# A change to a kernel

A Trainium2 kernel in raw Bass. Each change is traced through the code before it is run; then its result is given, and at the end why.

## The inputs

From the reference program:

~~~python
kernel_name = 'mk_adj_resnorm_d2_adj_r2_9e34f1'
~~~

The reference program's inputs, by name, type and shape:

~~~text
x: float32 [4096, 256]
adj: float32 [4096, 4096]
L0_gnn_Wks: float32 [8, 256, 64]
L0_gnn_Wqs: float32 [8, 256, 64]
L0_gnn_Wvs: float32 [8, 256, 64]
L0_gnn_Wo: float32 [8, 64, 256]
L1_gnn_W_neigh: float32 [256, 256]
L1_gnn_b_neigh: float32 [256]
L1_gnn_W_self: float32 [256, 256]
L1_gnn_b_self: float32 [256]
~~~

## The kernel

This version passes the check below. Parts that the changes do not touch are left out, as marked.

~~~python
from contextlib import ExitStack
import concourse.bass as bass
from concourse import mybir
P = 128
CHUNK = 1024
SUB = 512
LN_EPS = 1e-5
DEG_EPS = 1e-5
MASK_VAL = 1e16
IDENTITY_BIAS = 0.01
LOWEST = -3.0e38
ALU = mybir.AluOpType
ACT = mybir.ActivationFunctionType
AX = mybir.AxisListType
F32 = mybir.dt.float32
F16 = mybir.dt.float16
def gnn_two_layers(nc, x, adj, Wks, Wqs, Wvs, Wo, W_neigh, b_neigh, W_self, b_self, out):
    N, D = x.shape
    H, _, KD = Wks.shape
    T = N // P
    DC = D // P
    NC = N // CHUNK
# ... lines 23 to 27 left out
    Q_HEADS = (3, 4, 7)
    assert 2 * KD == P and D == 2 * P and NC == 4 and NS == 8 and H == 8
    scratch = nc.dram_tensor("x_plus_attention", [N, D], F32, kind="Internal").ap()
    with ExitStack() as ctx:
        def sb(name, shape, dt):
            return ctx.enter_context(nc.sbuf_tensor(name, shape, dt))
        def sem(name):
            return ctx.enter_context(nc.semaphore(name))
# ... lines 36 to 38 left out
        mask = sb("mask", [P, 2, N], F32)
# ... lines 40 to 42 left out
        wq = sb("wq", [P, DC, H, KD], F32)
        wreg = sb("wreg", [P, H, D], F32)
        x_tile = sb("x_tile", [P, D], F32)
        xT_tile = sb("xT_tile", [P, DC, P], F32)
        y_tile = sb("y_tile", [P, D], F32)
# ... lines 48 to 51 left out
        ident = sb("ident", [P, P], F32)
        y_stat = sb("y_stat", [P, 6], F32)
        y_mean_var = sb("y_mean_var", [P, 2], F32)
        mean_var = sb("mean_var", [P, T, 2], F32)
        chunk_max = sb("chunk_max", [P, 2, NC], F32)
        neg_max = sb("neg_max", [P, 2], F32)
        chunk_sum = sb("chunk_sum", [P, 2, NC], F32)
        row_sum = sb("row_sum", [P, 1], F32)
        inv_sum = sb("inv_sum", [P, 1], F32)
        landing, addmask = mask[:, 0, :], mask[:, 1, :]
        vflat = vstack[:, :, :, :].rearrange("p h t k -> p (h t k)")
        x_all = vflat[:, 0:2 * T * D].bitcast(F32).rearrange("p (t d) -> p t d", d=D)
        k_pair = vflat[:, 2 * T * D:2 * T * D + 4 * N].rearrange(
            "p (i s n) -> p i s n", i=2, s=2)
        xT_all = prob
        wflat = wreg[:, :, :].rearrange("p h d -> p (h d)")
        wk = wflat[:, 0:DC * H * KD].rearrange("p (c h k) -> p c h k", c=DC, h=H)
        wv = wflat[:, DC * H * KD:2 * DC * H * KD].rearrange("p (c h k) -> p c h k", c=DC, h=H)
# ... lines 70 to 76 stand in the diff
        def carve(first, *shape):
            n = 1
            for s in shape:
                n *= s
# ... lines 81 to 95 stand in the diff
        inv_deg = [carve(5956 + i, 1) for i in range(2)]
        stats1 = [carve(5960 + 8 * i, 6) for i in range(2)]
        mean_var1 = [carve(5976 + 2 * i, 2) for i in range(2)]
        std1 = [carve(5980 + i, 1) for i in range(2)]
# ... lines 100 to 105 stand in the diff
        turn_ps = [banks[:, 4 + i, :] for i in range(3)]
        av_ps = banks[:, 7, 0:2 * P]
        def bank_of(h, use):
            before = sum(q < h for q in Q_HEADS)
            late = int(h in Q_HEADS)
            place = {"project": 4, "queries": 5}.get(use)
            if place is None:
                place = use if use < 4 else use + 1 + late
            return turn_ps[((NS + 1) * h + before + place) % 3]
        assert (H * (NS + 1) + len(Q_HEADS)) % 3 == 0
        x_loaded = [sem(f"x_loaded_{i}") for i in range(4)]
        wkv_loaded, wq_loaded, wo_loaded = sem("wkv_loaded"), sem("wq_loaded"), sem("wo_loaded")
        xtile_loaded, adj_loaded, y_stored = sem("xtile_loaded"), sem("adj_loaded"), sem("y_stored")
        const_ready, const_step = sem("const_ready"), sem("const_step")
        xT_filled, xT_emptied = sem("xT_filled"), sem("xT_emptied")
        kv_filled, kv_hi, kv_lo = sem("kv_filled"), sem("kv_hi"), sem("kv_lo")
        k_spread = [sem(f"k_spread_{i}") for i in range(2)]
        q_spread = [sem(f"q_spread_{i}") for i in range(2)]
        scores_ready, masked_ready, neg_max_ready = (
            sem("scores_ready"), sem("masked_ready"), sem("neg_max_ready"))
        exp_ready, transposed = sem("exp_ready"), sem("transposed")
        hi_ready, lo_ready, av_done = sem("hi_ready"), sem("lo_ready"), sem("av_done")
        parts_ready, head_ready, projected, y_added = (
            sem("parts_ready"), sem("head_ready"), sem("projected"), sem("y_added"))
        sum_ready, inv_ready = sem("sum_ready"), sem("inv_ready")
        xT_made, xT_ready = sem("xT_made"), sem("xT_ready")
        q_made, q_hi_ready, q_lo_ready = sem("q_made"), sem("q_hi_ready"), sem("q_lo_ready")
        pool_step, mask_ready = sem("pool_step"), sem("mask_ready")
        y_loaded = [sem(f"y_loaded_{i}") for i in range(4)]
        y_last_loaded, w1_loaded = sem("y_last_loaded"), sem("w1_loaded")
        adj1_loaded = [sem(f"adj1_loaded_{i}") for i in range(2)]
        out_stored = [sem(f"out_stored_{i}") for i in range(2)]
        mv_kept = sem("mv_kept")
# ... lines 139 to 155 stand in the diff
        scratch_rows = scratch.rearrange("(t p) d -> t p d", p=P)
        out_rows = out.rearrange("(t p) d -> t p d", p=P)
        block = ctx.enter_context(nc.Block())
        def wait_apart(eng, semaphore, value):
            eng.wait_ge(semaphore, value)
            eng.nop(nofuse=True)
        @block.sync
        def _(sp):
            for i in range(4):
                sp.dma_start(x_all[:, i * T // 4:(i + 1) * T // 4, :],
                             x[i * N // 4:(i + 1) * N // 4, :].rearrange("(t p) d -> p t d", p=P)
                             ).then_inc(x_loaded[i], 16)
            for c in range(DC):
                sp.dma_start(wk[:, c], Wks[:, c * P:(c + 1) * P, :].rearrange("h p k -> p h k")
                             ).then_inc(wkv_loaded, 16)
                sp.dma_start(wv[:, c], Wvs[:, c * P:(c + 1) * P, :].rearrange("h p k -> p h k")
                             ).then_inc(wkv_loaded, 16)
                sp.dma_start(wq[:, c], Wqs[:, c * P:(c + 1) * P, :].rearrange("h p k -> p h k")
                             ).then_inc(wq_loaded, 16)
            sp.dma_start(x_tile[:, :], x_rows[0]).then_inc(xtile_loaded, 16)
            sp.dma_start(landing, adj_rows[0]).then_inc(adj_loaded, 16)
            def spread_q(t, part):
                sp.wait_ge(q_lo_ready, 2 * t + part + 1)
                even = slice(part * HH, (part + 1) * HH, 2)
                odd = slice(part * HH + 1, (part + 1) * HH, 2)
                for q in (q_hi, q_lo):
                    for half in range(2):
                        sp.dma_start(q[half * KD:(half + 1) * KD, odd, :], q[KD:P, even, :]
                                     ).then_inc(q_spread[part], 16)
                sp.wait_ge(q_spread[part], 96 * t + 64)
                for q in (q_hi, q_lo):
                    sp.dma_start(q[KD:P, even, :], q[0:KD, even, :]).then_inc(q_spread[part], 16)
            for part in range(2):
                spread_q(0, part)
            for j in range(H // 2):
                for s, ready in enumerate((kv_hi, kv_lo)):
                    sp.wait_ge(ready, (j + 1) * NS)
                    for e in range(2):
                        sp.dma_start(kstack[s * KD:(s + 1) * KD, 2 * j + e, :],
                                     k_pair[e * KD:(e + 1) * KD, j % 2, s, :]).then_inc(k_spread[j % 2], 16)
            sp.wait_ge(kv_filled, H // 2 * NS + T)
            for half in range(2):
                sp.dma_start(wreg[half * KD:(half + 1) * KD], Wo.rearrange("h k o -> k h o")
                             ).then_inc(wo_loaded, 16)
            def next_tile(t):
                sp.wait_ge(mask_ready, t * NC + NC)
                sp.dma_start(landing, adj_rows[t + 1]).then_inc(adj_loaded, 16)
            def store_tile(t):
                sp.wait_ge(y_added, t * H + H)
                sp.dma_start(scratch_rows[t], y_tile[:, :]).then_inc(y_stored, 16)
            def next_x(t):
                sp.wait_ge(y_added, t * H + 1)
                sp.dma_start(x_tile[:, :], x_rows[t + 1]).then_inc(xtile_loaded, 16)
# ... lines 209 to 214 left out
            with sp.Fori(1, T - 1) as t:
# ... lines 216 to 220 left out
            sp.wait_ge(transposed, (T * H - 1) * NS)
            for i, (w, b) in enumerate(((W_self, b_self), (W_neigh, b_neigh))):
                sp.dma_start(w_raw[i], w.rearrange("(c p) f -> p c f", p=P)).then_inc(w1_loaded, 16)
                sp.dma_start(bias_bc[i], b.rearrange("(a f) -> a f", a=1).broadcast_to([P, D])
                             ).then_inc(w1_loaded, 16)
            sp.wait_ge(scores_ready, T * H * NC)
            sp.wait_ge(y_stored, 16 * (T - 1))
            for i in range(4):
                a, b = i * T // 4, min((i + 1) * T // 4, T - 1)
                sp.dma_start(h32[:, a:b, :], scratch[a * P:b * P, :].rearrange("(t p) d -> p t d", p=P)
                             ).then_inc(y_loaded[i], 16)
            sp.wait_ge(mask_ready, T * NC)
            sp.dma_start(mask[:, 0, :], adj_rows[0]).then_inc(adj1_loaded[0], 16)
            store_tile(T - 1)
            sp.wait_ge(y_stored, 16 * T)
            sp.dma_start(h32[:, T - 1, :], scratch_rows[T - 1]).then_inc(y_last_loaded, 16)
            sp.wait_ge(masked_ready, T * H * NC)
# ... lines 238 to 244 stand in the diff
                    sp.wait_ge(out_ready, 2 * t2 + i + 1)
                    sp.dma_start(out_rows[2 * t2 + i], o_tile[i]).then_inc(out_stored[i], 16)
            next_adj(0)
            with sp.Fori(1, T // 2 - 1) as t2:
                next_adj(t2)
                store_out(t2 - 1)
            store_out(T // 2 - 2)
            store_out(T // 2 - 1)
            for i in range(2):
                sp.wait_ge(out_stored[i], 16 * (T // 2))
        @block.gpsimd
        def _(pool):
            pool.memset(ident[:, :], 0.0).then_inc(const_step, 1)
            pool.wait_ge(const_step, 1)
            pool.affine_select(out=ident[:, :], in_=ident[:, :], compare_op=ALU.not_equal, fill=1.0,
                               base=0, pattern=[[-1, P]], channel_multiplier=1).then_inc(const_ready, 1)
            pool.wait_ge(const_ready, 1)
            POOL_STEPS = NC + 5
            def prepare_mask(t, c):
                cols = slice(c * CHUNK, (c + 1) * CHUNK)
                if c == 0:
                    wait_apart(pool, adj_loaded, 16 * t + 16)
                pool.tensor_scalar(landing[:, cols], landing[:, cols], -1.0, None, ALU.add
                                   ).then_inc(pool_step, 1)
            def mask_diagonal(t):
                base = POOL_STEPS * t + NC
                here = bass.ds(t * P, P)
                pool.wait_ge(pool_step, base)
                pool.tensor_copy(diag[:, :], mask[:, 0, here]).then_inc(pool_step, 1)
                wait_apart(pool, pool_step, base + 1)
                pool.tensor_scalar(diag_pos[:, :], diag[:, :], 0.0, IDENTITY_BIAS / MASK_VAL,
                                   ALU.max, ALU.add).then_inc(pool_step, 1)
                pool.wait_ge(pool_step, base + 2)
                pool.tensor_tensor(diag_pos[:, :], diag_pos[:, :], ident[:, :], ALU.mult
# ... lines 279 to 282 left out
                pool.tensor_tensor(mask[:, 0, here], diag[:, :], diag_pos[:, :], ALU.add
                                   ).then_inc(pool_step, 1)
            def write_mask(t, c):
                if c == 0:
                    wait_apart(pool, pool_step, POOL_STEPS * (t + 1))
                cols = slice(c * CHUNK, (c + 1) * CHUNK)
                pool.tensor_scalar(addmask[:, cols], landing[:, cols], MASK_VAL, None, ALU.mult
                                   ).then_inc(mask_ready, 1)
            for c in range(NC):
# ... lines 292 to 295 left out
            with pool.Fori(0, T - 1) as t:
# ... lines 297 to 299 left out
                for c in range(NC):
                    wait_apart(pool, masked_ready, (t * H + H - 1) * NC + c + 1)
                    write_mask(t + 1, c)
        @block.tensor
        def _(pe):
            def make_xT(t):
                bank = bank_of(Q_HEADS[0], "queries")
                pe.wait_ge(xtile_loaded, 16 * t + 16)
                for c in range(DC):
                    mm = pe.transpose(bank[:, c * P:(c + 1) * P], x_tile[:, c * P:(c + 1) * P], ident[:, :])
                mm.then_inc(xT_made, 1)
            def make_q(t, part):
                bank = bank_of(Q_HEADS[1 + part], "queries")
                pe.wait_ge(xT_ready, t + 1)
                for j in range(HH // 2):
                    h = part * HH + 2 * j
                    for c in range(DC):
                        mm = pe.matmul(bank[:, j * P:(j + 1) * P],
# ... lines 318 to 320 left out
                mm.then_inc(q_made, 1)
            pe.wait_ge(const_ready, 1)
            for n in range(DC * T // BS):
# ... lines 324 to 327 left out
                for b in range(BS):
                    blk = n * BS + b
                    mm = pe.transpose(banks[:, n % 8, b * P:(b + 1) * P],
                                      x_all[:, blk % T, (blk // T) * P:(blk // T + 1) * P], ident[:, :])
                mm.then_inc(xT_filled, 1)
            pe.wait_ge(xT_emptied, DC * T // BS)
            pe.wait_ge(wq_loaded, 16 * DC)
# ... lines 335 to 338 left out
            pe.wait_ge(wkv_loaded, 16 * 2 * DC)
            n = 0
            for j in range(H // 2):
                for m in range(NS):
                    if n >= 8:
                        pe.wait_ge(kv_lo, n - 7)
                    for c in range(DC):
                        mm = pe.matmul(banks[:, n % 8, :],
# ... lines 347 to 349 left out
                    mm.then_inc(kv_filled, 1)
                    n += 1
            for t in range(T):
                pe.wait_ge(kv_lo, n - 7)
                for c in range(DC):
                    mm = pe.matmul(banks[:, n % 8, :], xT_all[:, c, t * P:(t + 1) * P],
                                   wv[:, c].rearrange("p h k -> p (h k)"),
                                   start=(c == 0), stop=(c == DC - 1))
                mm.then_inc(kv_filled, 1)
# ... lines 359 to 362 left out
            def scores(g, h, c, t):
                if c == 0 and h % HH == 0:
                    pe.wait_ge(q_spread[h // HH], 96 * (t + 1))
                if not (isinstance(g, int) and g == 0 and c < 2):
                    pe.wait_ge(masked_ready, g * NC + c - 1)
                for part, q in enumerate((q_hi, q_lo)):
                    for b in range(CHUNK // SUB):
                        mm = pe.matmul(score_ps[c % 2][:, b, :], q[:, h, :],
                                       kstack[:, h, c * CHUNK + b * SUB:c * CHUNK + (b + 1) * SUB],
                                       start=(part == 0), stop=(part == 1), skip_group_check=True)
                mm.then_inc(scores_ready, 1)
            def turn(g, h, s):
                if s % 2 == 0:
                    pe.wait_ge(exp_ready, g * NC + s // 2 + 1)
                bank = bank_of(h, s)
                for b in range(BS):
                    m = s * BS + b
                    mm = pe.transpose(bank[:, b * P:(b + 1) * P], prob[:, h % 2, m * P:(m + 1) * P],
                                      ident[:, :])
                mm.then_inc(transposed, 1)
            def values(g, h, s):
                pe.wait_ge(lo_ready, g * NS + s + 1)
                for b in range(BS):
                    m = s * BS + b
                    mm = pe.matmul(av_ps, vstack[:, h, m, :],
                                   probT[:, s % NPT, b].rearrange("p s q -> p (s q)"),
                                   start=(m == 0), stop=(m == T - 1))
                mm.then_inc(av_done, 1)
            def project(g, h):
                pe.wait_ge(head_ready, g + 1)
                mm = pe.matmul(bank_of((h + 1) % H, "project")[:, 0:D], head_out[:, :], wreg[:, h, :],
                               start=True, stop=True)
                mm.then_inc(projected, 1)
# ... lines 396 to 398 left out
            def tile(t, first=False, last=False):
                for h in range(H):
# ... lines 401 to 403 left out
                    before = not (first and h == 0)
# ... lines 405 to 419 left out
                    if before:
                        pe.wait_ge(parts_ready, g)
                    values(g, h, 0)
                    values(g, h, 1)
                    if before:
                        project(g - 1, ph)
# ... lines 426 to 428 left out
                    if late:
                        if not last:
# ... lines 431 to 436 left out
                    values(g, h, 2)
                    if late:
                        pe.wait_ge(y_added, g)
# ... lines 440 to 444 left out
                    values(g, h, 3)
                    if not late:
                        if before:
                            pe.wait_ge(y_added, g)
                    elif not last:
# ... lines 450 to 452 left out
                            pe.wait_ge(q_lo_ready, 2 * t + 2 + Q_HEADS.index(h))
                    turn(g, h, 6)
                    values(g, h, 4)
                    turn(g, h, 7)
                    nh2, nt2 = (h + 2, t) if h < H - 2 else (h + 2 - H, t + 1)
                    if not (last and h >= H - 2):
                        scores(g + 2, nh2, 0, nt2)
                    values(g, h, 5)
            tile(0, first=True)
# ... lines 462 to 471 stand in the diff
                    for o in range(2):
# ... lines 473 to 479 stand in the diff
                    if t >= 2:
                        pe.wait_ge(hT_ready, t - 1)
                    for c in range(DC):
                        mm = pe.transpose(banks[:, 2 + t % 2, c * P:(c + 1) * P],
                                          h32[:, t, c * P:(c + 1) * P], ident[:, :])
                    mm.then_inc(hT_made, 1)
# ... lines 486 to 500 stand in the diff
                for b in range(8):
                    m = 8 * k + b
                    mm = pe.transpose(bank[:, b * P:(b + 1) * P], adj16[i][:, m * P:(m + 1) * P],
                                      ident16[:, :])
                mm.then_inc(adjT_made, 1)
            def aggregate(t, i, k):
                pe.wait_ge(adjT_by_act if k % 2 == 0 else adjT_by_dve, 2 * t + k // 2 + 1)
# ... lines 508 to 555 stand in the diff
                act.wait_ge(xT_filled, n + 1)
                blk = n * BS
                act.activation(xT_all[:, blk // T, (blk % T) * P:(blk % T + BS) * P], banks[:, n % 8, :],
                               ACT.Copy).then_inc(xT_emptied, 1)
            def copy_xT(t):
                act.wait_ge(xT_made, t + 1)
                act.activation(xT_tile[:, :, :].rearrange("p c q -> p (c q)"),
                               bank_of(Q_HEADS[0], "queries")[:, 0:D], ACT.Copy).then_inc(xT_ready, 1)
            def high_q(t, part):
                act.wait_ge(q_made, 2 * t + part + 1)
                act.activation(q_hi[:, part * HH:(part + 1) * HH:2, :],
                               bank_of(Q_HEADS[1 + part], "queries")[:, 0:2 * P].rearrange(
                                   "p (j q) -> p j q", j=2), ACT.Copy, scale=SCALE).then_inc(q_hi_ready, 1)
# ... lines 569 to 572 left out
            for j in range(H // 2):
                for m in range(NS):
# ... lines 575 to 577 left out
                    act.activation(k_pair[:, j % 2, 0, m * SUB:(m + 1) * SUB], banks[:, n % 8, :], ACT.Copy
# ... lines 579 to 582 left out
            for t in range(T):
                act.wait_ge(kv_filled, n + 1)
                act.activation(vstack[:, :, t, 0:KD], banks[:, n % 8, :].rearrange("p (h k) -> p h k", h=H),
                               ACT.Copy).then_inc(kv_hi, 1)
                n += 1
            def exps(g, h, c):
                if c == 0:
                    act.wait_ge(neg_max_ready, g + 1)
                cols = prob[:, h % 2, c * CHUNK:(c + 1) * CHUNK]
                act.activation(cols, cols, ACT.Exp, bias=neg_max[:, h % 2:h % 2 + 1],
                               accum_out=chunk_sum[:, h % 2, c:c + 1]).then_inc(exp_ready, 1)
            def high(g, h, s):
                act.wait_ge(transposed, g * NS + s + 1)
                act.activation(probT[:, s % NPT, :, 0, :], bank_of(h, s).rearrange("p (b q) -> p b q", b=BS),
                               ACT.Copy).then_inc(hi_ready, 1)
            def take_parts(g):
                act.wait_ge(av_done, g * NS + NS)
                act.activation(head_parts[:, :, :].rearrange("p s q -> p (s q)"), av_ps, ACT.Copy
                               ).then_inc(parts_ready, 1)
            exps(0, 0, 0)
            def tile(t, first=False, last=False):
                for h in range(H):
# ... lines 605 to 608 left out
                    if not (first and h == 0):
                        take_parts(g - 1)
# ... lines 611 to 614 left out
                    if h in Q_HEADS and not last:
                        if h == Q_HEADS[0]:
                            copy_xT(t + 1)
                        else:
                            high_q(t + 1, Q_HEADS.index(h) - 1)
                    high(g, h, 4)
                    high(g, h, 5)
                    high(g, h, 6)
                    if not (last and h == H - 1):
                        exps(g + 1, h + 1, 0)
                    high(g, h, 7)
            tile(0, first=True)
# ... lines 627 to 653 stand in the diff
                act.wait_ge(adjT_made, 4 * t + k + 1)
                if not (isinstance(t, int) and t < 2):
                    act.wait_ge(agg_done, t - 1)
                act.activation(adjT[i][:, 8 * k * P:8 * (k + 1) * P], banks[:, k, :].bitcast(F16), ACT.Copy
                               ).then_inc(adjT_by_act, 1)
            def scale_low(t, i):
                act.wait_ge(agg_done, t + 1)
# ... lines 661 to 677 stand in the diff
                    more = not (last and i == 1)
                    before = not (first and i == 0)
                    if before:
# ... lines 681 to 688 stand in the diff
                        convert(t + 2, i, t2 + 1)
                    if before:
                        deviation(t - 1, 1 - i)
            pair(0, first=True)
            with act.Fori(1, T // 2 - 1) as t2:
# ... lines 694 to 700 stand in the diff
            def low_q(t, part):
                dve.wait_ge(q_hi_ready, 2 * t + part + 1)
                even = slice(part * HH, (part + 1) * HH, 2)
                dve.scalar_tensor_tensor(out=q_lo[:, even, :],
                                         in0=bank_of(Q_HEADS[1 + part], "queries")[:, 0:2 * P].rearrange(
                                             "p (j q) -> p j q", j=2), scalar=SCALE, in1=q_hi[:, even, :],
                                         op0=ALU.mult, op1=ALU.subtract).then_inc(q_lo_ready, 1)
            low_q(0, 0)
            low_q(0, 1)
            n = 0
            for j in range(H // 2):
                for m in range(NS):
                    dve.wait_ge(kv_hi, n + 1)
                    cols = slice(m * SUB, (m + 1) * SUB)
                    dve.tensor_tensor(k_pair[:, j % 2, 1, cols], banks[:, n % 8, :], k_pair[:, j % 2, 0, cols],
                                      ALU.subtract).then_inc(kv_lo, 1)
                    n += 1
            for t in range(T):
                dve.wait_ge(kv_hi, n + 1)
                dve.tensor_tensor(vstack[:, :, t, KD:P], banks[:, n % 8, :].rearrange("p (h k) -> p h k", h=H),
                                  vstack[:, :, t, 0:KD], ALU.subtract).then_inc(kv_lo, 1)
                n += 1
            def y_stats(t):
                dve.wait_ge(y_added, t * H + H)
                dve.bn_stats(y_stat[:, :], y_tile[:, :]).then_inc(stats_ready, 1)
            def y_aggr(t):
                wait_apart(dve, stats_ready, t + 1)
                dve.bn_aggr(y_mean_var[:, :], y_stat[:, :]).then_inc(mv_ready, 1)
            def y_keep(t):
                wait_apart(dve, mv_ready, t + 1)
                dve.tensor_copy(mean_var[:, bass.ds(t, 1), :].rearrange("p t s -> p (t s)"), y_mean_var[:, :]
                                ).then_inc(mv_kept, 1)
            def add_mask(g, h, c, t):
                if h == 0:
                    wait_apart(dve, mask_ready, t * NC + c + 1)
                wait_apart(dve, scores_ready, g * NC + c + 1)
                cols = slice(c * CHUNK, (c + 1) * CHUNK)
                dve.tensor_tensor_reduce(prob[:, h % 2, cols],
                                         score_ps[c % 2].rearrange("p b n -> p (b n)"), addmask[:, cols],
                                         1.0, LOWEST, ALU.add, ALU.max,
                                         chunk_max[:, h % 2, c:c + 1]).then_inc(masked_ready, 1)
            def max_of_row(g, h):
                dve.wait_ge(masked_ready, g * NC + NC)
                dve.tensor_reduce(neg_max[:, h % 2:h % 2 + 1], chunk_max[:, h % 2, :], AX.X, ALU.max,
                                  negate=True).then_inc(neg_max_ready, 1)
            def low(g, h, s):
                dve.wait_ge(hi_ready, g * NS + s + 1)
                dve.tensor_tensor(probT[:, s % NPT, :, 1, :], bank_of(h, s).rearrange("p (b q) -> p b q", b=BS),
                                  probT[:, s % NPT, :, 0, :], ALU.subtract).then_inc(lo_ready, 1)
            def add_parts(g):
                dve.wait_ge(parts_ready, g + 1)
                dve.tensor_tensor(head_out[:, :], head_parts[:, 0, :], head_parts[:, 1, :], ALU.add
                                  ).then_inc(head_ready, 1)
            def sum_row(g, h):
                dve.wait_ge(exp_ready, g * NC + NC)
                dve.tensor_reduce(row_sum[:, :], chunk_sum[:, h % 2, :], AX.X, ALU.add).then_inc(sum_ready, 1)
            def invert_sum(g):
                dve.wait_ge(sum_ready, g + 1)
                dve.reciprocal(inv_sum[:, :], row_sum[:, :]).then_inc(inv_ready, 1)
            def add_head(g, h, t):
                dve.wait_ge(projected, g + 1)
                dve.wait_ge(inv_ready, g + 1)
                if h > 0:
                    dve.wait_ge(y_added, g)
                else:
                    dve.wait_ge(xtile_loaded, 16 * t + 16)
                    if not (isinstance(t, int) and t == 0):
                        dve.wait_ge(y_stored, 16 * t)
                dve.scalar_tensor_tensor(out=y_tile[:, :], in0=bank_of((h + 1) % H, "project")[:, 0:D],
                                         scalar=inv_sum[:, 0:1],
                                         in1=x_tile[:, :] if h == 0 else y_tile[:, :],
                                         op0=ALU.mult, op1=ALU.add).then_inc(y_added, 1)
            for c in range(NC):
                add_mask(0, 0, c, 0)
            max_of_row(0, 0)
            def tile(t, first=False, last=False):
                for h in range(H):
                    g = t * H + h
                    ahead = not (last and h == H - 1)
# ... lines 780 to 784 left out
                    if not (first and h == 0):
                        add_parts(g - 1)
# ... lines 787 to 790 left out
                    if h in Q_HEADS:
                        add_head(g - 1, (h - 1) % H, t)
                    if ahead:
                        add_mask(g + 1, nh, 2, nt)
                    if h not in Q_HEADS and not (first and h == 0):
                        add_head(g - 1, (h - 1) % H, t)
                    sum_row(g, h)
                    if h in Q_HEADS[1:] and not last:
                        low_q(t + 1, Q_HEADS.index(h) - 1)
                    if not first and h == 0:
                        y_stats(t - 1)
                    low(g, h, 4)
                    if not first and h == 0:
                        y_aggr(t - 1)
                    invert_sum(g)
                    if ahead:
                        add_mask(g + 1, nh, 3, nt)
                        max_of_row(g + 1, nh)
                    low(g, h, 5)
                    if not first and h == 0:
                        y_keep(t - 1)
                    low(g, h, 6)
                    low(g, h, 7)
            tile(0, first=True)
# ... lines 815 to 854 stand in the diff
            def empty_adj(t, i, k):
                dve.wait_ge(adjT_made, 4 * t + k + 1)
                if not (isinstance(t, int) and t < 2):
                    dve.wait_ge(agg_done, t - 1)
                dve.tensor_copy(adjT[i][:, 8 * k * P:8 * (k + 1) * P], banks[:, k, :].bitcast(F16)
# ... lines 860 to 870 stand in the diff
                dve.wait_ge(z_step, 4 * t + 2)
                dve.bn_stats(stats1[i], z[i]).then_inc(z_step, 1)
                wait_apart(dve, z_step, 4 * t + 3)
                dve.bn_aggr(mean_var1[i], stats1[i]).then_inc(z_step, 1)
# ... lines 875 to 881 stand in the diff
                                  ALU.subtract, ALU.mult).then_inc(out_ready, 1)
            degree(0, 0)
            empty_adj(0, 0, 1)
            empty_adj(0, 0, 3)
            def pair(t2, first=False, last=False):
                for i in range(2):
                    t = 2 * t2 + i
                    more = not (last and i == 1)
                    if not (first and i == 0):
                        neighbours(t - 1, 1 - i)
                    if more:
# ... lines 893 to 895 left out
                    if not (first and i == 0):
                        add_and_relu(t - 1, 1 - i)
                        normalise(t - 1, 1 - i, t2 - 1 + i)
            pair(0, first=True)
            with dve.Fori(1, T // 2 - 1) as t2:
                pair(t2)
            pair(T // 2 - 1, last=True)
# ... lines 903 to 926 left out
~~~

## The check

Each version is built for the chip and then run in the instruction-level simulator with its race detector on. The run must end, and the outputs must be finite and agree with the reference within bounds. A version can fail by a data race, a semaphore race, a deadlock, NaN or inf, wrong values, a read of memory that it has not written, or a refusal by the build. The simulator fills memory that was never written with NaN and refuses most reads of bytes that still belong to an earlier tile.

## Change 1, to the kernel above

~~~diff
--- before.py
+++ after.py
@@ -70,7 +70,7 @@
         kflat = kstack[:, :, :].rearrange("p h n -> p (h n)")
         h32 = kflat[:, 0:2 * T * D].bitcast(F32).rearrange("p (t d) -> p t d", d=D)
         self_term = kflat[:, 2 * T * D:4 * T * D].bitcast(F32).rearrange("p (t d) -> p t d", d=D)
-        hsplit = vflat[:, 0:2 * T * D].rearrange("p (t s d) -> p t s d", t=T, s=2)
+        gsplit = vflat[:, 0:2 * T * D].rearrange("p (t s d) -> p t s d", t=T, s=2)
         adj16 = [vflat[:, 2 * T * D + i * N:2 * T * D + (i + 1) * N] for i in range(2)]
         adjT = [vflat[:, 2 * T * D + (2 + i) * N:2 * T * D + (3 + i) * N] for i in range(2)]
         pflat = prob[:, :, :].rearrange("p a n -> p (a n)")
@@ -81,15 +81,14 @@
             v = pflat[:, first:first + n]
             return v if len(shape) == 1 else v.rearrange("p (a b) -> p a b", a=shape[0])
         w_raw = [carve(0, 2, D), carve(512, 2, D)]
-        wT = [carve(1024, DC, D), carve(1536, DC, D)]
+        wT = carve(1024, DC, 2 * D)
         bias_bc = [carve(2048, D), carve(2304, D)]
         bias_sum = carve(2560, D)
         hT = [carve(2816 + i * D, DC, P) for i in range(2)]
         std_all = carve(3328, T)
         inv_std_all = carve(3360, T)
         agg_lo = [carve(3392 + i * D, D) for i in range(2)]
-        h_neigh = [carve(3904 + i * D, D) for i in range(2)]
-        hnT = [carve(4416 + i * D, DC, P) for i in range(2)]
+        neigh = [carve(3904 + i * D, D) for i in range(2)]
         z = [carve(4928 + i * D, D) for i in range(2)]
         o_tile = [carve(5440 + i * D, D) for i in range(2)]
         deg = [carve(5952 + i, 1) for i in range(2)]
@@ -100,6 +99,7 @@
         inv_std1 = [carve(5984 + i, 1) for i in range(2)]
         eps_col = carve(5988, 1)
         deg_raw = [carve(5990 + i, 1) for i in range(2)]
+        deg_part = [carve(5992 + NC * i, NC) for i in range(2)]
         ident16 = carve(6016, P // 2).bitcast(F16)
         banks = ctx.enter_context(nc.psum_tensor("banks", [P, 8, 512], F32))
         score_ps = [banks[:, 2 * i:2 * i + 2, :] for i in range(2)]
@@ -139,17 +139,15 @@
         stats_ready, mv_ready, std_ready, inv_std_ready, normed = (
             sem("stats_ready"), sem("mv_ready"), sem("std_ready"), sem("inv_std_ready"), sem("normed"))
         eps_ready, bias_ready, ident16_ready = sem("eps_ready"), sem("bias_ready"), sem("ident16_ready")
-        h_hi_ready, h_lo_ready = sem("h_hi_ready"), sem("h_lo_ready")
+        g_hi_ready, g_lo_ready = sem("g_hi_ready"), sem("g_lo_ready")
         wT_made, wT_ready = sem("wT_made"), sem("wT_ready")
-        hT_made, hT_ready, self_made, self_ready = (
-            sem("hT_made"), sem("hT_ready"), sem("self_made"), sem("self_ready"))
+        hT_made, hT_ready, linear_made, self_ready = (
+            sem("hT_made"), sem("hT_ready"), sem("linear_made"), sem("self_ready"))
         adj16_ready, adjT_made, adjT_by_act, adjT_by_dve = (
             sem("adj16_ready"), sem("adjT_made"), sem("adjT_by_act"), sem("adjT_by_dve"))
-        agg_done, agg_lo_ready, deg_ready, inv_deg_ready, h_neigh_ready = (
-            sem("agg_done"), sem("agg_lo_ready"), sem("deg_ready"), sem("inv_deg_ready"),
-            sem("h_neigh_ready"))
-        hnT_made, hnT_ready, lin_done, z_step = (
-            sem("hnT_made"), sem("hnT_ready"), sem("lin_done"), sem("z_step"))
+        agg_done, agg_lo_ready, deg_part_ready, deg_raw_ready, inv_deg_ready, neigh_ready, z_step = (
+            sem("agg_done"), sem("agg_lo_ready"), sem("deg_part_ready"), sem("deg_raw_ready"),
+            sem("inv_deg_ready"), sem("neigh_ready"), sem("z_step"))
         std1_ready, out_ready = sem("std1_ready"), sem("out_ready")
         adj_rows = adj.rearrange("(t p) m -> t p m", p=P)
         x_rows = x.rearrange("(t p) d -> t p d", p=P)
@@ -238,7 +236,10 @@
             sp.dma_start(mask[:, 1, :], adj_rows[1]).then_inc(adj1_loaded[1], 16)
             def next_adj(t2):
                 for i in range(2):
-                    sp.wait_ge(adj16_ready, 2 * t2 + i + 1)
+                    if isinstance(t2, int) and t2 == 0:
+                        sp.wait_ge(deg_part_ready, NC * (i + 1))
+                    else:
+                        sp.wait_ge(adj16_ready, 2 * t2 + i - 1)
                     sp.dma_start(mask[:, i, :], adj_rows[2 * t2 + i + 2]).then_inc(adj1_loaded[i], 16)
             def store_out(t2):
                 for i in range(2):
@@ -462,10 +463,7 @@
             with pe.Fori(1, T - 1) as t:
                 tile(t)
             tile(T - 1, last=True)
-            values(T * H - 1, H - 1, 6)
-            values(T * H - 1, H - 1, 7)
-            project(T * H - 1, H - 1)
-            pe.wait_ge(y_added, T * H)
+            pe.wait_ge(masked_ready, T * H * NC)
             pe.wait_ge(w1_loaded, 64)
             for i in range(2):
                 for c in range(DC):
@@ -473,7 +471,11 @@
                         mm = pe.transpose(banks[:, i, c * D + o * P:c * D + (o + 1) * P],
                                           w_raw[i][:, o, c * P:(c + 1) * P], ident[:, :])
                 mm.then_inc(wT_made, 1)
+            values(T * H - 1, H - 1, 6)
+            values(T * H - 1, H - 1, 7)
+            project(T * H - 1, H - 1)
             pe.wait_ge(wT_ready, 2)
+            pe.wait_ge(y_added, T * H)
             for t in range(T + 1):
                 if t < T:
                     pe.wait_ge(normed, t + 1)
@@ -486,15 +488,18 @@
                 if t >= 1:
                     u = t - 1
                     pe.wait_ge(hT_ready, u + 1)
-                    if u >= 2:
-                        pe.wait_ge(self_ready, u - 1)
+                    if u >= 4:
+                        pe.wait_ge(g_lo_ready, u - 3)
                     for c in range(DC):
-                        mm = pe.matmul(banks[:, 4 + u % 2, 0:D], hT[u % 2][:, c, :], wT[0][:, c, :],
+                        mm = pe.matmul(banks[:, 4 + u % 4, :], hT[u % 2][:, c, :], wT[:, c, :],
                                        start=(c == 0), stop=(c == DC - 1))
-                    mm.then_inc(self_made, 1)
+                    mm.then_inc(linear_made, 1)
             def turn_adj(t, i, k):
                 if k == 0:
-                    pe.wait_ge(adj16_ready, t + 1)
+                    if isinstance(t, int) and t < 2:
+                        pe.wait_ge(deg_part_ready, NC * (t + 1))
+                    else:
+                        pe.wait_ge(adj16_ready, t - 1)
                 if not (isinstance(t, int) and t == 0):
                     pe.wait_ge(adjT_by_act if k % 2 == 0 else adjT_by_dve, 2 * t + k // 2 - 1)
                 bank = banks[:, k, :].bitcast(F16)
@@ -508,48 +513,28 @@
                 for b in range(8):
                     m = 8 * k + b
                     mm = pe.matmul(banks[:, 4 + i, :], adjT[i][:, m * P:(m + 1) * P],
-                                   hsplit[:, m].rearrange("p s d -> p (s d)"),
+                                   gsplit[:, m].rearrange("p s d -> p (s d)"),
                                    start=(m == 0), stop=(m == T - 1))
                 if k == 3:
                     mm.then_inc(agg_done, 1)
-            def turn_neigh(t, i):
-                pe.wait_ge(h_neigh_ready, t + 1)
-                for c in range(DC):
-                    mm = pe.transpose(banks[:, 6, c * P:(c + 1) * P], h_neigh[i][:, c * P:(c + 1) * P],
-                                      ident[:, :])
-                mm.then_inc(hnT_made, 1)
-            def linear(t, i):
-                pe.wait_ge(hnT_ready, t + 1)
-                for c in range(DC):
-                    mm = pe.matmul(banks[:, 7, 0:D], hnT[i][:, c, :], wT[1][:, c, :],
-                                   start=(c == 0), stop=(c == DC - 1))
-                mm.then_inc(lin_done, 1)
-            pe.wait_ge(self_ready, T)
-            pe.wait_ge(h_lo_ready, T)
+            pe.wait_ge(hT_ready, T)
             pe.wait_ge(ident16_ready, 1)
             for k in range(4):
                 turn_adj(0, 0, k)
+            pe.wait_ge(g_lo_ready, T)
             def pair(t2, first=False, last=False):
                 for i in range(2):
                     t = 2 * t2 + i
-                    more = not (last and i == 1)
-                    before = not (first and i == 0)
                     for k in range(4):
-                        if more:
+                        if not (last and i == 1):
                             turn_adj(t + 1, 1 - i, k)
-                        if k == 0 and t2 != 0 if isinstance(t2, int) else k == 0:
-                            pe.wait_ge(h_neigh_ready, t - 1)
+                        if k == 0 and not first:
+                            pe.wait_ge(neigh_ready, t - 1)
                         aggregate(t, i, k)
-                        if k == 0 and before:
-                            turn_neigh(t - 1, 1 - i)
-                        if k == 2 and before:
-                            linear(t - 1, 1 - i)
             pair(0, first=True)
             with pe.Fori(1, T // 2 - 1) as t2:
                 pair(t2)
             pair(T // 2 - 1, last=True)
-            turn_neigh(T - 1, 1)
-            linear(T - 1, 1)
         @block.scalar
         def _(act):
             for n in range(DC * T // BS):
@@ -627,27 +612,43 @@
             with act.Fori(1, T - 1) as t:
                 tile(t)
             tile(T - 1, last=True)
-            take_parts(T * H - 1)
             for i in range(2):
                 act.wait_ge(wT_made, i + 1)
-                act.activation(wT[i].rearrange("p c o -> p (c o)"), banks[:, i, :], ACT.Copy
+                act.activation(wT[:, :, i * D:(i + 1) * D],
+                               banks[:, i, :].rearrange("p (c o) -> p c o", c=DC), ACT.Copy
                                ).then_inc(wT_ready, 1)
+            take_parts(T * H - 1)
+            def deviations(first, last, kept):
+                act.wait_ge(mv_kept, kept)
+                act.activation(std_all[:, first:last], mean_var[:, first:last, 1], ACT.Sqrt, bias=eps_col
+                               ).then_inc(std_ready, 1)
+            def convert_chunk(i, c):
+                if c == 0:
+                    act.wait_ge(adj1_loaded[i], 16)
+                cols = slice(c * CHUNK, (c + 1) * CHUNK)
+                act.activation(adj16[i][:, cols], mask[:, i, cols], ACT.Copy,
+                               accum_out=deg_part[i][:, c:c + 1]).then_inc(deg_part_ready, 1)
             act.wait_ge(eps_ready, 1)
-            act.wait_ge(mv_kept, T)
-            act.activation(std_all, mean_var[:, :, 1], ACT.Sqrt, bias=eps_col).then_inc(std_ready, 1)
-            for t in range(T):
-                act.wait_ge(normed, t + 1)
-                act.activation(hsplit[:, t, 0, :], h32[:, t, :], ACT.Copy).then_inc(h_hi_ready, 1)
-                act.wait_ge(hT_made, t + 1)
-                if t >= 2:
-                    act.wait_ge(self_made, t - 1)
-                act.activation(hT[t % 2].rearrange("p c q -> p (c q)"), banks[:, 2 + t % 2, 0:D], ACT.Copy
-                               ).then_inc(hT_ready, 1)
+            deviations(0, T - 1, T - 1)
+            for t in range(T + 1):
+                if t < T:
+                    act.wait_ge(hT_made, t + 1)
+                    if t >= 2:
+                        act.wait_ge(linear_made, t - 1)
+                    act.activation(hT[t % 2].rearrange("p c q -> p (c q)"), banks[:, 2 + t % 2, 0:D],
+                                   ACT.Copy).then_inc(hT_ready, 1)
+                if t == T // 2:
+                    deviations(T - 1, T, T)
+                if t >= 1:
+                    act.wait_ge(linear_made, t)
+                    act.activation(gsplit[:, t - 1, 0, :], banks[:, 4 + (t - 1) % 4, D:2 * D], ACT.Copy
+                                   ).then_inc(g_hi_ready, 1)
+                if t % 3 == 0 and 0 < t <= 6 * NC:
+                    convert_chunk((t // 3 - 1) // NC, (t // 3 - 1) % NC)
             def convert(t, i, t2):
                 act.wait_ge(adj1_loaded[i], 16 * t2 + 16)
-                if not (isinstance(t, int) and t < 2):
-                    act.wait_ge(adjT_made, 4 * t - 4)
-                    act.wait_ge(inv_deg_ready, 2 * t - 2)
+                act.wait_ge(adjT_made, 4 * t - 4)
+                act.wait_ge(inv_deg_ready, 2 * t - 2)
                 act.activation(adj16[i], mask[:, i, :], ACT.Copy, accum_out=deg_raw[i]
                                ).then_inc(adj16_ready, 1)
             def empty_adj(t, i, k):
@@ -661,17 +662,11 @@
                 act.wait_ge(inv_deg_ready, 2 * t + 2)
                 act.activation(agg_lo[i], banks[:, 4 + i, D:2 * D], ACT.Copy, scale=inv_deg[i]
                                ).then_inc(agg_lo_ready, 1)
-            def copy_neigh(t, i):
-                act.wait_ge(hnT_made, t + 1)
-                act.activation(hnT[i].rearrange("p c q -> p (c q)"), banks[:, 6, 0:D], ACT.Copy
-                               ).then_inc(hnT_ready, 1)
             def deviation(t, i):
                 act.wait_ge(z_step, 4 * t + 4)
                 act.activation(std1[i], mean_var1[i][:, 1:2], ACT.Sqrt, bias=eps_col).then_inc(std1_ready, 1)
-            convert(0, 0, 0)
             empty_adj(0, 0, 0)
             empty_adj(0, 0, 2)
-            convert(1, 1, 0)
             def pair(t2, first=False, last=False):
                 for i in range(2):
                     t = 2 * t2 + i
@@ -681,8 +676,6 @@
                         scale_low(t - 1, 1 - i)
                     if more:
                         empty_adj(t + 1, 1 - i, 0)
-                    if before:
-                        copy_neigh(t - 1, 1 - i)
                     if more:
                         empty_adj(t + 1, 1 - i, 2)
                     if not last:
@@ -694,7 +687,6 @@
                 pair(t2)
             pair(T // 2 - 1, last=True)
             scale_low(T - 1, 1)
-            copy_neigh(T - 1, 1)
             deviation(T - 1, 1)
         @block.vector
         def _(dve):
@@ -815,40 +807,51 @@
             with dve.Fori(1, T - 1) as t:
                 tile(t)
             tile(T - 1, last=True)
-            add_parts(T * H - 1)
-            add_head(T * H - 1, H - 1, T - 1)
-            y_stats(T - 1)
-            y_aggr(T - 1)
-            y_keep(T - 1)
             dve.memset(eps_col, LN_EPS).then_inc(eps_ready, 1)
             dve.tensor_copy(ident16, ident[:, :]).then_inc(ident16_ready, 1)
             dve.wait_ge(w1_loaded, 64)
             dve.tensor_tensor(bias_sum, bias_bc[0], bias_bc[1], ALU.add).then_inc(bias_ready, 1)
-            dve.wait_ge(std_ready, 1)
-            dve.reciprocal(inv_std_all, std_all).then_inc(inv_std_ready, 1)
-            dve.wait_ge(inv_std_ready, 1)
+            add_parts(T * H - 1)
+            add_head(T * H - 1, H - 1, T - 1)
+            def invert_deviations(first, last, count):
+                dve.wait_ge(std_ready, count)
+                dve.reciprocal(inv_std_all[:, first:last], std_all[:, first:last]).then_inc(inv_std_ready, 1)
+                dve.wait_ge(inv_std_ready, count)
+            def normalise_y(t):
+                if t == T - 1:
+                    dve.wait_ge(y_last_loaded, 16)
+                elif t % (T // 4) == 0:
+                    dve.wait_ge(y_loaded[t // (T // 4)], 16)
+                dve.tensor_scalar(h32[:, t, :], h32[:, t, :], mean_var[:, t, 0:1],
+                                  inv_std_all[:, t:t + 1], ALU.subtract, ALU.mult).then_inc(normed, 1)
+            def take_linear(u):
+                dve.wait_ge(linear_made, u + 1)
+                dve.tensor_tensor(self_term[:, u, :], banks[:, 4 + u % 4, 0:D], bias_sum, ALU.add
+                                  ).then_inc(self_ready, 1)
+                dve.wait_ge(g_hi_ready, u + 1)
+                dve.tensor_tensor(gsplit[:, u, 1, :], banks[:, 4 + u % 4, D:2 * D], gsplit[:, u, 0, :],
+                                  ALU.subtract).then_inc(g_lo_ready, 1)
+            y_stats(T - 1)
+            y_aggr(T - 1)
             dve.wait_ge(bias_ready, 1)
-            AHEAD = 2
+            invert_deviations(0, T - 1, 1)
+            y_keep(T - 1)
+            AHEAD = 3
             for t in range(T + AHEAD):
+                if t == T - 1:
+                    invert_deviations(T - 1, T, 2)
                 if t < T:
-                    if t == T - 1:
-                        dve.wait_ge(y_last_loaded, 16)
-                    elif t % (T // 4) == 0:
-                        dve.wait_ge(y_loaded[t // (T // 4)], 16)
-                    dve.tensor_scalar(h32[:, t, :], h32[:, t, :], mean_var[:, t, 0:1],
-                                      inv_std_all[:, t:t + 1], ALU.subtract, ALU.mult).then_inc(normed, 1)
+                    normalise_y(t)
                 if t >= AHEAD:
-                    u = t - AHEAD
-                    dve.wait_ge(h_hi_ready, u + 1)
-                    dve.tensor_tensor(hsplit[:, u, 1, :], h32[:, u, :], hsplit[:, u, 0, :], ALU.subtract
-                                      ).then_inc(h_lo_ready, 1)
-                    dve.wait_ge(self_made, u + 1)
-                    dve.tensor_tensor(self_term[:, u, :], banks[:, 4 + u % 2, 0:D], bias_sum, ALU.add
-                                      ).then_inc(self_ready, 1)
+                    take_linear(t - AHEAD)
+            for i in range(2):
+                dve.wait_ge(deg_part_ready, NC * (i + 1))
+                dve.tensor_reduce(deg_raw[i], deg_part[i], AX.X, ALU.add).then_inc(deg_raw_ready, 1)
+                dve.wait_ge(deg_raw_ready, i + 1)
             def degree(t, i):
-                dve.wait_ge(adj16_ready, t + 1)
                 if not (isinstance(t, int) and t < 2):
-                    dve.wait_ge(h_neigh_ready, t - 1)
+                    dve.wait_ge(adj16_ready, t - 1)
+                    dve.wait_ge(neigh_ready, t - 1)
                 dve.tensor_scalar(deg[i], deg_raw[i], DEG_EPS, None, ALU.add).then_inc(inv_deg_ready, 1)
                 dve.wait_ge(inv_deg_ready, 2 * t + 1)
                 dve.reciprocal(inv_deg[i], deg[i]).then_inc(inv_deg_ready, 1)
@@ -860,11 +863,11 @@
                                 ).then_inc(adjT_by_dve, 1)
             def neighbours(t, i):
                 dve.wait_ge(agg_lo_ready, t + 1)
-                dve.scalar_tensor_tensor(out=h_neigh[i], in0=banks[:, 4 + i, 0:D], scalar=inv_deg[i],
-                                         in1=agg_lo[i], op0=ALU.mult, op1=ALU.add).then_inc(h_neigh_ready, 1)
+                dve.scalar_tensor_tensor(out=neigh[i], in0=banks[:, 4 + i, 0:D], scalar=inv_deg[i],
+                                         in1=agg_lo[i], op0=ALU.mult, op1=ALU.add).then_inc(neigh_ready, 1)
             def add_and_relu(t, i):
-                dve.wait_ge(lin_done, t + 1)
-                dve.tensor_tensor(z[i], banks[:, 7, 0:D], self_term[:, t, :], ALU.add).then_inc(z_step, 1)
+                dve.wait_ge(neigh_ready, t + 1)
+                dve.tensor_tensor(z[i], neigh[i], self_term[:, t, :], ALU.add).then_inc(z_step, 1)
                 dve.wait_ge(z_step, 4 * t + 1)
                 dve.scalar_tensor_tensor(out=z[i], in0=z[i], scalar=0.0, in1=h32[:, t, :],
                                          op0=ALU.max, op1=ALU.add).then_inc(z_step, 1)
@@ -875,7 +878,7 @@
             def normalise(t, i, stored):
                 dve.wait_ge(std1_ready, t + 1)
                 dve.reciprocal(inv_std1[i], std1[i]).then_inc(inv_std_ready, 1)
-                dve.wait_ge(inv_std_ready, t + 2)
+                dve.wait_ge(inv_std_ready, t + 3)
                 if not (isinstance(stored, int) and stored <= 0):
                     dve.wait_ge(out_stored[i], 16 * stored)
                 dve.tensor_scalar(o_tile[i], z[i], mean_var1[i][:, 0:1], inv_std1[i],
~~~

### Trace

1. The hunks, in order.
- Views: `gsplit` takes `hsplit`'s bytes. `wT` becomes one `[DC, 2D]` view at 1024. `neigh` replaces `h_neigh`, `hnT` goes, `deg_part` is added at 5992.
- Semaphores: `g_hi_ready`, `g_lo_ready`, `linear_made`, `deg_part_ready`, `deg_raw_ready` and `neigh_ready` appear; the `hnT_*` ones and `lin_done` go.
- SP: `next_adj` waits on `deg_part_ready` first, then on a shifted `adj16_ready`.
- PE: weight transposes (banks 0, 1) move before the last `values`. The linear runs 512 wide over banks 4 to 7. `turn_neigh` and `linear` go.
- ACT: weight copies precede `take_parts`, deviations come in two parts, `g_hi` and chunked conversion are added, and `copy_neigh` goes.
- DVE: constants move before `add_parts`; `take_linear`, `deg_part` reductions, `neigh` in `z`, and `inv_std_ready` at `t + 3`.

2. Space. N is 4096, T is 32, D is 256. `wT` covers words 1024 to 2047, ending where `bias_bc` starts. `deg_part` covers 5992 to 5995 and 5996 to 5999, after `deg_raw` (5990, 5991) and before `ident16` at 6016. No views overlap.

3. Does the early `dve.memset(eps_col, ...)` hit live probabilities? Words 5988 and 6016 lie in `prob[:, 1]`, which head 7 uses. DVE's last `low(g, h, 7)` waits for `hi_ready` at its full count, and ACT's `high` waited for `transposed` at its full count. Every transpose read of head 7 is therefore finished. `bias_sum` lies in head 6's half, whose transposes precede `w1_loaded`. Both are ordered.

4. PE weight transposes write banks 0 and 1. `pe.wait_ge(masked_ready, T * H * NC)` means DVE has emptied every score bank. That wait can be met, since the last head's masks are added during the head before it. SP issues the weights after `transposed >= 255*8`, independent of the last `values`. ACT copies after `high(...,7)`, then does `take_parts`; DVE waits for `w1_loaded`, then does `add_parts`; PE does `values`, then `project`. No cycle forms.

5. Layout of `wT`. Bank i holds `(c o)`, and ACT places it at `wT[:, c, i*D:(i+1)*D]`. Columns 0:D of the product are the self term and D:2D the neighbour term, as `take_linear` reads them. Applying W before aggregation is equal by linearity, since the degree scale is per row. The output is 512 fp32, exactly one bank.

6. Deviations. `deviations(0, 31, 31)` needs `mv_kept` 31, given by `y_keep(30)` in the last tile's head 0. DVE then waits for `std_ready` 1, and only afterwards writes column 31 in `y_keep(T - 1)`. At ACT t=16 the second part waits for `mv_kept` 32, already issued. DVE needs `std_ready` 2 only at t=31. `inv_std_ready` holds 2 before the tile loop, so the first reciprocal makes it 3, matching `t + 3` at t=0; at t=31 it is 34.

7. Loop over linear tiles. For u=4 PE waits for `g_lo_ready` 1, so bank 4's tile 0 is consumed; for u=31 it waits for 28. `hT[0]` at t=2 waits for `linear_made` 1. Transpose t waits for `hT_ready` t-1 (the visible `t >= 2` line agrees). DVE at t=3 issues `normed` 4 before asking for linear 0, while PE needs only `normed` 2 for it. At the end, DVE t=34 needs linear 31, made at PE t=32. No cycle.

8. Is dropping the wait on `self_ready` safe? `self_term` for u is written just before the `g_lo` instruction of u on DVE. The Trainium skill says the VectorE queue is strict FIFO and that a later operation does not start until the pipeline empties. PE waits for `g_lo_ready` 32 before aggregation, and DVE gets back through `agg_done` and `agg_lo_ready` before `add_and_relu`. The read is behind a real completion.

9. Bank sharing in `take_linear`. DVE reads `banks[:, 4 + u % 4, 0:D]` after `linear_made` u+1; ACT reads columns D:2D of the same bank after the same count. Nothing orders the two. Both are reads of disjoint columns, so neither changes a value in a memory-race sense. The PSUM page of the Trainium skill, however, counts reads against reads in one bank and quadrant as a collision on silicon. Only the second DVE read waits for `g_hi_ready`. For u=0, DVE may reach its wait before the matmul ends, so the overlap is possible. The check is a simulator with a race detector, and whether it flags a pair of reads is not settled by the printed lines. This remains an open risk.

10. Chunked conversion. ACT runs it at t=3,6,...,24, indexes 0 to 7: `deg_part_ready` reaches 4 after tile 0 and 8 after tile 1. The targets start at halfword 16384 of `vstack`, whose readers ended before PE passed `y_added`. `gsplit` lies in 0 to 16383 and is written after the same point. SP reloads `mask[:, 0]` after 4 and `mask[:, 1]` after 8. DVE reduces each sum after 4 and 8 and waits for `deg_raw_ready` before `degree`.

11. Shifted counts. `convert(2)` is the first `adj16_ready` increment. `turn_adj(2)` waits for 1, `degree(2)` for 1, and `next_adj(1)` for 1 and 2. The last, tile 31, is count 30, and `t - 1` gives 30. `convert(2)` waits for `adjT_made` 4 and `inv_deg_ready` 2, so `adj16[0]` and `deg_raw[0]` have been used. ACT issues it after emptying tile 1's transposes, which PE makes in the first pair; no deadlock.

12. Banks in the adjacency phase. `hT_ready` 32 frees banks 2 and 3, and `wT_ready` 2 freed 0 and 1. `g_lo_ready` 32 frees 4 and 5 before the first `aggregate`. Tile 2 reuses bank 4 after `neigh_ready` 1; tile 31 waits for 30. `agg_lo` reuse follows from that wait through `agg_done`.

13. `neigh[i]` is written and read by DVE alone, with `neigh_ready` t+1 waited for before the read. Its reuse two tiles later follows in the same queue behind the wait for `z_step` 4t+1, which shows that read complete. The unprinted tail of DVE is untouched by the diff.

14. Weighing: counts, layouts and buffer lifetimes close. The riskiest new access is the paired ACT and DVE read of bank 4+u%4. The write lifetime there is closed by `pe.wait_ge(g_lo_ready, u - 3)`; only a read-against-read conflict stays open. The forecast is a pass, with a bank conflict as the main alternative.

Verdict before the run: it passes the check (chance of passing: 70 in 100).

### Result

The version failed with a data race.

~~~text
PsumBankConflict: PSUM bank conflict (core 0): Activation READ(banks) and the earlier DVE READ(banks) both use PSUM bank 4, partitions 0-31, and nothing orders them: the earlier instruction is DVE instruction #5609 and engine Activation is only synchronized with DVE instructions through #5606.
Prior Instruction I-6906 : DVE TensorTensor wait:S[linear_made]>=1 out=[dt.float32@kstack_set+8192:[[16384, 128], [1, 256]]] in=[dt.float32@banks_set+2048:[[4096, 128], [1, 256]], dt.float32@prob_set+2560:[[8192, 128], [1, 256]]] op=AluOpType.add  update:S[self_ready]++1
Current Instruction I-5143 : ACT Activation wait:S[linear_made]>=1 out=[dt.float16@vstack_set:[[32768, 128], [1, 256]]] in=[dt.float32@banks_set+2304:[[4096, 128], [1, 256]], 0, 1, 0] func=ActivationFunctionType.Copy  update:S[g_hi_ready]++1
~~~

## Trying a fix

Step 9 found it: for u=0, ACT's `g_hi` read (offset 2304) and DVE's self-term read #5609 (offset 2048) both wait only for `linear_made` 1 and share bank 4. DVE's `g_hi_ready` wait must precede its first bank read; that orders every u.

~~~diff
--- before.py
+++ after.py
@@ -827,7 +827,7 @@
             def take_linear(u):
                 dve.wait_ge(linear_made, u + 1)
+                dve.wait_ge(g_hi_ready, u + 1)
                 dve.tensor_tensor(self_term[:, u, :], banks[:, 4 + u % 4, 0:D], bias_sum, ALU.add
                                   ).then_inc(self_ready, 1)
-                dve.wait_ge(g_hi_ready, u + 1)
                 dve.tensor_tensor(gsplit[:, u, 1, :], banks[:, 4 + u % 4, D:2 * D], gsplit[:, u, 0, :],
                                   ALU.subtract).then_inc(g_lo_ready, 1)
~~~

ACT's read of each bank now completes before either DVE read, and PE reuses the bank only after `g_lo_ready`, so the next ACT read follows too. `take_linear` already needed the same `g_hi_ready` count, and ACT's copy needs nothing from the self term, so no cycle is added. In the adjacency phase `neighbours` already waits for `agg_lo_ready`. The remaining risk is a fault hidden behind this first one, in the later counts or in left-out lines. Chance of passing: 88 in 100.

The patched version passed the check.

The run confirms the new order and, within the check, the counts left unchanged; the patched version was not run on a chip. The patch cures the fault and gives up only the overlap of the two reads, which was the fault. The cause's "must precede its first bank read" is too strong: an ACT wait for `self_ready` t before its `g_hi` copy would order the pair too. The `linear_made` wait in `take_linear` is now implied.

## Why change 1 failed

Two engines must not use one PSUM bank and quadrant at once, two reads and disjoint columns included; the message and the Trainium skill's PSUM page both give this rule. Before the change ACT took its high half from `h32` in SBUF, so in that loop only DVE read banks 4 and 5. On a chip an actual overlap raises `PSUM_COLLISION` and mostly returns wrong data to colliding readers.

The trace in hindsight. Step 9 went wrong in its weighing. It found the pair, said "Nothing orders the two", cited the page that counts reads against reads, and then left it as "not settled by the printed lines". The rule on that page includes two reads, so the unordered pair was reason enough to forecast a failure. The kernel's own `low` waits for `hi_ready` before reading the bank that ACT's `high` reads, which is the missing order. Step 14 then ranked the open pair below a pass.

Step 8 leans on the pipeline emptying between operations, though the Trainium skill's VectorE page warns that this does not make a read-after-write safe. The semaphore path that the step names next, through `g_lo_ready`, `agg_done` and `agg_lo_ready`, is what carries it. The recounted waits of steps 7 and 11 hold, and the patched version passed with them unchanged.

To carry over. When a change lets two engines access one PSUM bank and quadrant, check that something orders one access after the other's completion. Two reads count, and so do accesses to different columns, as here with ScalarE and VectorE on one matmul output.
